# A change to a kernel

A Trainium2 kernel in raw Bass. Each change is traced through the code before it is run; then its result is given, and at the end why.

## The inputs

From the reference program:

~~~python
kernel_name = 'mk_vit_tower_cls_d1_tok_img256_r4_778c12'
~~~

The reference program's inputs, by name, type and shape:

~~~text
x: float32 [32, 1, 224, 224]
cls_tok: float32 [1, 1, 64]
L0_tok_W: float32 [64, 49]
L0_tok_b: float32 [64]
L0_tok_pos: float32 [1, 1024, 64]
L0_attn_dt: float32 [64, 16]
L0_attn_B_w: float32 [16, 64]
L0_attn_C_w: float32 [64, 16]
L0_attn_conv_w: float32 [64, 1, 4]
L0_attn_conv_b: float32 [64]
L0_attn_in_w: float32 [128, 64]
L0_attn_in_b: float32 [128]
L0_attn_out_w: float32 [64, 64]
L0_attn_out_b: float32 [64]
L0_attn_gamma: float32 [64]
L0_attn_beta: float32 [64]
L0_ffn_ln1_w: float32 [64]
L0_ffn_ln2_w: float32 [64]
L0_ffn_wq: float32 [64, 64]
L0_ffn_wk: float32 [32, 64]
L0_ffn_wv: float32 [32, 64]
L0_ffn_wo: float32 [64, 64]
L0_ffn_router_w: float32 [8, 64]
L0_ffn_w1: float32 [8, 170, 64]
L0_ffn_w2: float32 [8, 64, 170]
L0_ffn_w3: float32 [8, 170, 64]
~~~

## The kernel

This version passes the check below. Parts that the changes do not touch are left out, as marked.

~~~python
from contextlib import ExitStack
import concourse.bass as bass
from concourse import mybir
F32 = mybir.dt.float32
BF16 = mybir.dt.bfloat16
F16 = mybir.dt.float16
ALU = mybir.AluOpType
ACT = mybir.ActivationFunctionType
AX_X = mybir.AxisListType.X
P = 128
D = 64
IMG, PATCH = 224, 7
# ... lines 13 to 20 left out
NH, NKV, HD = 4, 2, 16
QK = (NH + NKV) * HD
TILES = 8
# ... lines 24 to 30 left out
    kind, e = UNITS[i]
    return e if kind == "e" else NE + e
def unit_rows(i):
    kind, e = UNITS[i]
# ... lines 35 to 40 left out
START = 8
# ... lines 42 to 58 left out
def shape_constants():
    import numpy as np
    c = np.zeros((P, C_END), np.float32)
# ... lines 62 to 101 left out
def lay_out(a):
    import numpy as np
    def both(w):
        n, m = w.shape
        out = np.zeros((2 * n, 2 * m), np.float32)
# ... lines 107 to 114 left out
    early = (np.zeros((P, EARLY_END), np.float32), EARLY)
    late = (np.zeros((P, LATE_END), np.float32), LATE)
    vec = np.zeros((P, 32), np.float32)
# ... lines 118 to 152 left out
    for name in ("w1", "w3"):
        w, raw = a["L0_ffn_" + name], np.zeros((P, SLOTS * P), np.float32)
# ... lines 155 to 169 left out
        def sb(name, cols, dt=F32):
            return ctx.enter_context(nc.sbuf_tensor(name, [P, cols], dt))
# ... lines 172 to 198 left out
        self.psum = ctx.enter_context(nc.psum_tensor("psum", [P, 8, 512], F32))
        self.bank = [self.psum[:, i, :] for i in range(8)]
# ... lines 201 to 214 left out
def mix_order(pairs):
    order = []
    for s in range(-2, pairs + QUAD + 1):
# ... lines 218 to 220 left out
        step = [("embed", s + 2), ("mean", s + 1), ("scale", s)]
        step += {0: [("decay", g)], 2: [("c", p + 2), ("out", p), ("out", p + 1), ("gated", p + 2), ("gated", p + 3),
                     ("take_out", p), ("take_out", p + 1)],
                 3: [("out", p + 2), ("out", p + 3), ("take_out", p + 2), ("take_out", p + 3)]}.get(back, [])
        step += [("res", s), ("xp", s), ("var", s + 1)]
        step += [("states", g)] if back == 1 else []
        step.append(("conv", s - 1))
        step += {0: [("scan", g)], 1: [("c", p), ("gated", p), ("gated", p + 1)]}.get(back, [])
        by_group = ("decay", "scan", "states")
        order += [(kind, x) for kind, x in step if 0 <= x < (pairs // QUAD if kind in by_group else pairs)]
        order += [("first", n) for n in FIRST_AT.get(s, ())]
    return order
FIRST_PRODUCTS = (1, 4, 8, 10, 15, 17, 20, 22)
def mix_slots(pairs):
    products = []
    for kind, x in mix_order(pairs):
        if kind in ("embed", "mean", "res", "xp", "var", "decay", "out"):
# ... lines 238 to 245 left out
    earlier = {key: products[u - 4] if u >= 4 else None for u, key in enumerate(products)}
    return slot, earlier
def mix(nc, chip, dram, images):
    pairs = images // 2
    h_dram, o_dram = dram["h"], dram["mixed"]
    order = mix_order(pairs)
    slot, earlier = mix_slots(pairs)
    with ExitStack() as ctx:
        def sem(name):
            return ctx.enter_context(nc.semaphore(name))
# ... lines 256 to 271 left out
        names = """embed_ready h_ready mean_ready xc_ready sq_ready var_ready log_ready rstd_ready u_ready
            res_ready gate_ready xp_summed xp_ready conv_steps xconv_ready dt_ready decay_ready b_ready
            scan_ready bx_ready states_ready carried_ready y_ready c_ready g_ready out_ready o_ready
            stats_ready""".split()
# ... lines 276 to 285 left out
        def _(sp):
# ... lines 287 to 296 left out
            for kind, p in order:
# ... lines 298 to 326 left out
        def _(act):
            act.wait_ge(early_loaded, 16)
            for kind, x in order:
# ... lines 330 to 374 left out
        def _(dve):
# ... lines 376 to 379 left out
            for kind, x in order:
# ... lines 381 to 387 left out
                elif kind == "mean":
# ... lines 389 to 391 left out
                    dve.tensor_tensor(halves(xc[x % H_RING][:, :]), halves(h[x % H_RING][:, 1:T]),
                                      product(("mean", x)), ALU.subtract).then_inc(s["xc_ready"], 1)
# ... lines 394 to 420 left out
                elif kind == "states":
# ... lines 422 to 424 left out
                    dve.tensor_tensor(states[:, 1:], states[:, 1:], scan[:, :], ALU.subtract).then_inc(s["y_ready"], 1)
# ... lines 426 to 445 left out
                elif kind == "first" and x in (2, 7, 12, 13, 14, 18, 19, 21, 23, 24, 25, 26):
                    dve.wait_ge(first, x - 1)
                    if x == 2:
                        ins = dve.tensor_tensor(f_xc, chip.pos[:, 0:1], one_column(1), ALU.subtract)
# ... lines 450 to 467 left out
        def _(pe):
# ... lines 469 to 471 left out
            def slot_free(key):
                if earlier[key] is not None:
                    kind, x = earlier[key]
# ... lines 475 to 493 left out
            for kind, x in order:
# ... lines 495 to 548 left out
def normalize(nc, chip, dram, images):
    turns = images // 4
    with ExitStack() as ctx:
        counts = []
        def sem(name):
            counts.append(ctx.enter_context(nc.semaphore(name)))
            return counts[-1]
# ... lines 556 to 561 left out
        own, both, spread, var = small("own", 2), small("both", 1), small("spread", 1), small("var", 1)
# ... lines 563 to 572 left out
        rows_loaded, cleared, prepared, peaks = sem("rows_loaded"), sem("n_cleared"), sem("prepared"), sem("peaks")
        names = """scaled_ready h_ready mean_ready xc_ready sq_ready var_ready log_ready rstd_ready
            log2_ready norms_ready z_ready hn_ready""".split()
        s = {name: sem("n_" + name) for name in names}
        bank = chip.bank
# ... lines 578 to 582 left out
        def _(sp):
# ... lines 584 to 586 left out
            def store(i):
# ... lines 588 to 604 left out
            for i in range(turns - 1):
# ... lines 606 to 608 left out
                store(i)
            store(turns - 1)
# ... lines 611 to 613 left out
        def _(pool):
            pool.memset(ones[:, :], 1.0).then_inc(cleared, 1)
        @block.tensor
        def _(pe):
# ... lines 618 to 627 left out
            for i in range(turns):
# ... lines 629 to 636 left out
                if i == 2:
                    pe.wait_ge(prepared, START + 13)
                    pe.transpose(bank[7][0:2, 0:P], largest[:, :], chip.const(C_IDENT)).then_inc(peaks, 1)
                    pe.wait_ge(cleared, START + 1)
# ... lines 641 to 676 left out
        def _(dve):
            def prepare(i):
# ... lines 679 to 684 left out
                elif i in (1, 2):
# ... lines 686 to 691 left out
                    dve.tensor_reduce(largest[:, k:k + 1], w[:, :], AX_X, ALU.max)
                    dve.tensor_reduce(smallest[:, k:k + 1], w[:, :], AX_X, ALU.min).then_inc(prepared, 1)
                    if k == 1:
# ... lines 695 to 698 left out
                        dve.tensor_reduce(peak[0:2, :], bank[7][0:2, 0:P], AX_X, ALU.max).then_inc(prepared, 1)
# ... lines 700 to 711 left out
                elif i in (4, 5):
# ... lines 713 to 717 left out
                    dve.scalar_tensor_tensor(to[:, half:], rows_of[k][:, :], by, to[:, 0:half], ALU.mult, ALU.subtract)\
# ... lines 719 to 723 left out
            dve.tensor_tensor(spread[:, :], own[:, 0:1], both[:, :], ALU.subtract).then_inc(batch, 1)
# ... lines 725 to 734 left out
            dve.tensor_tensor(chip.v("bn_b"), chip.v("beta"), both[:, :], ALU.subtract).then_inc(batch, 1)
            for i in range(turns):
# ... lines 737 to 741 left out
                for k in range(2):
                    dve.wait_ge(s["mean_ready"], START + n[k])
                    dve.tensor_tensor(thirds(xc[k][:, :]), thirds(h[k][:, :]), chip.thirds(3 * k), ALU.subtract)\
# ... lines 745 to 753 left out
HI, MID, LO = range(3)
Q_TERMS = (HI, HI, MID, HI, LO, MID)
K_TERMS = (HI, MID, HI, LO, HI, MID)
TERMS = len(Q_TERMS)
SPLIT = TERMS * HD
BIASED = SPLIT + 3
M_COLS = TILES * NH + 1
# ... lines 761 to 771 left out
    return [(c, j, max(lo, P * j), hi - max(lo, P * j))
            for c, (lo, hi) in enumerate(Q_CHUNKS) for j in range(9) if P * j < hi]
MAX_ITEMS = max_items()
SETS = prob_sets()
N_MAX, N_SETS = len(MAX_ITEMS), len(SETS)
DIAGONAL_SETS = [t for t, (c, j, _, _) in enumerate(SETS) if P * j >= Q_CHUNKS[c][0] and j < TILES]
def diagonal_alone(q):
    tile, _, heads, first, n, _ = MAX_ITEMS[q]
    return tile < TILES and heads == 1 and first + n == P * (tile + 1)
LAST_SET = [max(t for t, x in enumerate(SETS) if x[0] == c) for c in range(3)]
RING = 8
def value_groups():
    groups, first = [], 0
    for last in LAST_SET:
        while first <= last:
            alone = first == last
            groups.append([first] if alone else [first, first + 1])
            first = groups[-1][-1] + 1
    return groups
VALUE_GROUPS = value_groups()
def attention_tasks(images):
    tasks = {}
    def task(engine, key, cost, order, *after, lands=0.0):
        tasks[key] = (engine, cost, order, [x for x in after if x is not None], lands)
    def back(kind, m, x, per, n):
        at = m * per + x - n
        return (kind, *divmod(at, per)) if at >= 0 else None
    def earlier(kind, m, n, x=0):
        return (kind, m - n, x) if m >= n else None
# ... lines 801 to 808 stand in the diff
                 earlier("split", m, 1, 1) if c == 0 else None)
# ... lines 810 to 829 stand in the diff
            c, j, _, n = SETS[t]
            masked = 2 if P * j >= Q_CHUNKS[c][0] and j < TILES else 0
            for half in range(2):
                x = 2 * t + half
                task("pe", ("score", m, x), 0.02 + 2 * max(n * 0.00042, 0.06) , m + x / (2 * N_SETS),
                     ("place", m, 0) if x == 0 else None, back("exp", m, x, 2 * N_SETS, 2),
                     back("score", m, x, 2 * N_SETS, 1))
                ring = m * N_SETS + t - RING // 2
                freed = ("values", ring // N_SETS, group_of[ring % N_SETS]) if ring >= 0 else None
                task("act", ("exp", m, x), 0.15 + 2 * n * 0.00078, m + x / (2 * N_SETS), ("score", m, x), freed,
                     back("exp", m, x, 2 * N_SETS, 1))
                if masked:
                    task("pool", ("clear", m, x), 0.5, m + x / (2 * N_SETS) - 0.5, ("exp", m, x))
        for g, sets in enumerate(VALUE_GROUPS):
            c = SETS[sets[0]][0]
            first_of_chunk = SETS[sets[0]][1] == 0
            cost = 0.17 + sum(max(SETS[t][3] * 0.00181, 0.12) for t in sets)
            task("pe", ("values", m, g), cost, m + (sets[-1] + 2.5) / N_SETS, ("exp", m, 2 * sets[-1] + 1),
                 *[("clear", m, 2 * t + half) for t in sets if t in DIAGONAL_SETS for half in range(2)],
                 ("take_v", m, 0), back("gather", m, c, 3, 1) if first_of_chunk else None,
                 back("values", m, g, n_groups, 1))
        for c in range(3):
            w = Q_CHUNKS[c][1] - Q_CHUNKS[c][0]
            at = m + (LAST_SET[c] + 2.5) / N_SETS
            task("act", ("gather", m, c), 0.1 + w * 0.00083, at - 0.2, ("values", m, group_of[LAST_SET[c]]),
                 back("norm", m, c, 3, 1))
            task("dve", ("norm", m, c), 0.4 + w * 0.0042, at, ("gather", m, c), back("output", m, c, 3, 1))
# ... lines 857 to 863 stand in the diff
    tasks = attention_tasks(images)
    waiting = {key: len(x[3]) for key, x in tasks.items()}
    users = {}
    for key, x in tasks.items():
        for a in x[3]:
            users.setdefault(a, []).append(key)
    ready = {e: [] for e in ("pe", "dve", "act", "pool", "sp")}
    usable = {key: 0.0 for key in tasks}
    free = {e: 0.0 for e in ready}
    plan = {e: [] for e in ready}
    shared_reader, shared_free = None, 0.0
    for key, n in waiting.items():
        if n == 0:
            ready[tasks[key][0]].append(key)
    left = len(tasks)
    while left:
        best = None
        for e, keys in ready.items():
            for key in keys:
                start = max(free[e], usable[key])
                if key[0] in SHARED_READERS:
                    if shared_reader is not None:
                        continue
                    start = max(start, shared_free)
                rank = (start, tasks[key][2])
                if best is None or rank < best[0]:
                    best = (rank, e, key)
        (start, _), e, key = best
        _, cost, _, _, lands = tasks[key]
# ... lines 893 to 895 left out
        end = start + cost + (0.25 if e == "pe" else 0.15) + lands
# ... lines 897 to 902 left out
            waiting[user] -= 1
            if waiting[user] == 0:
                ready[tasks[user][0]].append(user)
        left -= 1
    return plan
def attend(nc, chip, dram, images):
    bank, psum = chip.bank, chip.psum
    dram["parts"] = nc.dram_tensor("scratch_parts", [2, QK, 3, TP], BF16, kind="Internal").ap()
    dram["shift"] = nc.dram_tensor("scratch_shift", [2, 3 * M_COLS, P], BF16, kind="Internal").ap()
    plan = attention_plan(images)
    shared_uses = [x for x in plan["pe"] if x[0] in SHARED_READERS]
    use_of = {x: n + 1 for n, x in enumerate(shared_uses)}
    with ExitStack() as ctx:
        counts = []
        def sem(name):
            counts.append(ctx.enter_context(nc.semaphore("a_" + name)))
            return counts[-1]
        def sb(name, cols, dt=F32):
            return ctx.enter_context(nc.sbuf_tensor("a_" + name, [P, cols], dt))
        hn = [sb(f"hn{k}", TP) for k in range(2)]
        z = [sb(f"z{k}", TP) for k in range(2)]
        by_cos, by_sin, qk = sb("by_cos", TP), sb("by_sin", TP), sb("qk", TP)
        rest = sb("rest", TP)
        parts = sb("parts", 3 * TP, BF16)
        flat = [sb(f"split{k}", (NH + NKV) * TP, BF16) for k in range(3)]
        split = [x[:, :].rearrange("p (h n) -> p h n", h=NH + NKV) for x in flat]
        values = [sb(f"values{k}", 9 * NKV * 32) for k in range(2)]
        v = [x[:, :].rearrange("p (t g c) -> p t g c", t=9, g=NKV) for x in values]
        probs = [sb(f"probs{r}", 2 * 384) for r in range(RING)]
# ... lines 932 to 938 stand in the diff
        unnormed, by_query, y = sb("unnormed", 384), sb("by_query", 384), sb("y", 384)
        den_recip = sb("den_recip", 384 // 32)
        x2 = sb("x2", TP)
        allowed, causal = [sb(f"allowed{k}", 512) for k in range(2)], sb("causal", 512)
        MAX_BANKS, SCORE_BANKS, SUM_BANK, SHARED_BANK = (0, 1), (2, 4), 6, 7
        shared, summed = bank[SHARED_BANK], bank[SUM_BANK]
        cleared = sem("cleared")
        hn_loaded = [sem(f"hn_loaded{k}") for k in range(2)]
        z_loaded = [sem(f"z_loaded{k}") for k in range(2)]
        shared_ready, shared_read = sem("shared_ready"), sem("shared_read")
        split_steps = sem("split_steps")
        parts_stored = sem("parts_stored")
        split_loaded = [sem(f"split_loaded{k}") for k in range(3)]
# ... lines 952 to 965 stand in the diff
        def _(sp):
            def load_hn(m):
                if m > 1:
                    sp.wait_ge(shared_ready, START + max(use_of["project", m - 2, 0], use_of["turn", m - 2, 5]))
                sp.dma_start(hn[m % 2][0:D, :], bass.AP(dram["hn"].tensor, m * D * TP, [[TP, D], [1, TP]]))\
                  .then_inc(hn_loaded[m % 2], 16)
            def load_z(m):
                if m > 1:
                    sp.wait_ge(shared_read, START + use_of["output", m - 2, 2])
                sp.dma_start(z[m % 2][0:D, :], bass.AP(dram["z"].tensor, m * D * TP, [[TP, D], [1, TP]]))\
                  .then_inc(z_loaded[m % 2], 16)
            def lay_out(m):
                if m > 2:
                    sp.wait_ge(scores, START + (m - 2) * 2 * N_SETS)
                if m > 1:
                    sp.wait_ge(split_loaded[(m - 2) % 3], START + ((m - 2) // 3 + 1) * SPLIT_DMAS)
                sp.wait_ge(split_steps, START + (m + 1) * NSPLIT)
                at, tensor = m % 2 * (QK * 3 * TP), dram["parts"].tensor
                sp.dma_start(bass.AP(tensor, at, [[3 * TP, QK], [1, 3 * TP]]), parts[0:QK, :]).then_inc(parts_stored, 16)
                sp.wait_ge(parts_stored, START + 16 * (m + 1))
                for t in range(TERMS):
                    rows = slice(HD * t, HD * (t + 1))
                    for first, n, term in ((0, NH, Q_TERMS[t]), (NH, NKV, K_TERMS[t])):
                        src = bass.AP(tensor, at + first * HD * 3 * TP + term * TP,
                                      [[3 * TP, HD], [HD * 3 * TP, n], [1, TP]])
                        sp.dma_start(split[m % 3][rows, first:first + n, :], src).then_inc(split_loaded[m % 3], 16)
            def place_shift(m):
                sp.wait_ge(shared_read, START + use_of["shift_rows", m, 0])
                at, tensor = m % 2 * (3 * M_COLS * P), dram["shift"].tensor
                sp.dma_start(bass.AP(tensor, at, [[P, 3 * M_COLS], [1, P]]), shift_row[0:3 * M_COLS, :])\
                  .then_inc(shift_stored, 16)
                sp.wait_ge(shift_stored, START + 16 * (m + 1))
                rows = slice(SPLIT, BIASED)
                sp.dma_start(split[m % 3][rows, 0:NH, 0:L], bass.AP(tensor, at, [[M_COLS * P, 3], [L, NH], [1, L]]))\
                  .then_inc(shift_placed[m % 3], 16)
                sp.dma_start(split[m % 3][rows, 0:NH, L:TP],
                             bass.AP(tensor, at + NH * L + 30, [[M_COLS * P, 3], [32, NH], [1, 2]]))\
                  .then_inc(shift_placed[m % 3], 16)
            def store_x2(m):
                sp.wait_ge(shared_read, START + use_of["output", m, 2])
                sp.dma_start(bass.AP(dram["x2"].tensor, m * D * TP, [[TP, D], [1, TP]]), x2[0:D, :])\
                  .then_inc(x2_stored, 16)
                sp.dma_start(bass.AP(dram["x2"].tensor, (images + m % 2) * D * TP + m // 2, [[TP, D], [1, 1]]),
                             x2[0:D, L:T], allow_slow_non_contiguous=True).then_inc(x2_stored, 16)
            sp.wait_ge(cleared, START + N_CLEARED)
            for kind, m, _ in plan["sp"]:
                if kind == "load_hn":
                    load_hn(m)
                elif kind == "load_z":
                    load_z(m)
                elif kind == "layout":
                    lay_out(m)
                elif kind == "place":
                    place_shift(m)
                elif kind == "store":
                    store_x2(m)
            sp.wait_ge(x2_stored, START + 32 * images)
        @block.gpsimd
        def _(pool):
            for k in range(2):
# ... lines 1026 to 1031 stand in the diff
            pool.wait_ge(cleared, START + N_CLEARED)
            p3 = parts[0:QK, :].rearrange("p (a n) -> p a n", a=3)
            def clear_later(m, x):
                t, half = divmod(x, 2)
# ... lines 1036 to 1045 stand in the diff
                elif x == 1:
                    pool.wait_ge(parts_stored, START + 16 * m)
                    pool.tensor_tensor(p3[:, HI, :], by_cos[0:QK, :], by_sin[0:QK, :], ALU.add).then_inc(split_steps, 1)
                elif x == 2:
                    pool.wait_ge(split_steps, START + m * NSPLIT + 2)
                    pool.tensor_tensor(rest[0:QK, :], qk[0:QK, :], p3[:, HI, :], ALU.subtract).then_inc(split_steps, 1)
                elif x == 3:
                    pool.tensor_tensor(p3[:, MID, :], qk[0:QK, :], p3[:, HI, :], ALU.subtract).then_inc(split_steps, 1)
                else:
                    pool.wait_ge(split_steps, START + m * NSPLIT + 4)
                    pool.tensor_tensor(p3[:, LO, :], rest[0:QK, :], p3[:, MID, :], ALU.subtract).then_inc(split_steps, 1)
        @block.scalar
        def _(act):
            act.wait_ge(cleared, START + N_CLEARED)
            def exponentials(m, x):
                t, half = divmod(x, 2)
                _, j, _, n = SETS[t]
                keys, at = P if j < TILES else 1, m * N_SETS + t
                if at >= RING // 2:
                    act.wait_ge(summed_sets, START + at - RING // 2 + 1)
                act.wait_ge(scores, START + 2 * m * N_SETS + x + 1)
                b = SCORE_BANKS[half]
                act.activation(pr[(2 * at + half) % RING][0:keys, :, 0:n], psum[0:keys, b:b + 2, 0:n], ACT.Exp,
                               scale=HD ** -0.5).then_inc(exps, 1)
            def take_v(m):
                act.wait_ge(shared_ready, START + use_of["project", m, 0])
                if m > 1:
                    act.wait_ge(summed_sets, START + (m - 1) * N_SETS)
                got = shared[:, 0:9 * NKV * HD].rearrange("p (t g c) -> p t g c", t=9, g=NKV)
# ... lines 1075 to 1077 left out
            def take_row(m):
                if m > 0:
                    act.wait_ge(shift_placed[(m - 1) % 3], START + ((m - 1) // 3 + 1) * SHIFT_DMAS)
                act.wait_ge(shared_ready, START + use_of["shift_rows", m, 0])
                act.activation(shift_row[0:3 * M_COLS, :], shared[:, :].bitcast(BF16)[0:3 * M_COLS, 0:P], ACT.Copy)\
                   .then_inc(shared_read, 1)
            def gather(m, c):
                w = Q_CHUNKS[c][1] - Q_CHUNKS[c][0]
                act.wait_ge(summed_sets, START + m * N_SETS + LAST_SET[c] + 1)
                act.wait_ge(turned, START + 3 * m + c)
                act.activation(unnormed[:, 0:w], summed[:, 0:w], ACT.Copy).then_inc(unnormed_ready, 1)
            for kind, m, x in plan["act"]:
                if kind == "exp":
                    exponentials(m, x)
                elif kind == "take_v":
                    take_v(m)
                elif kind == "take_row":
                    take_row(m)
                elif kind == "gather":
                    gather(m, x)
        @block.vector
        def _(dve):
            for k in range(2):
                dve.memset(hn[k][D:P, :], 0.0).then_inc(cleared, 1)
            for k in range(3):
                dve.memset(flat[k][SPLIT:P, NH * TP:], 1.0).then_inc(cleared, 1)
            dve.memset(causal[:, 0:512 - P], 0.0).then_inc(cleared, 1)
            dve.tensor_copy(causal[:, 512 - P:512], chip.const(C_MASK_Q)).then_inc(cleared, 1)
            dve.wait_ge(cleared, START + N_CLEARED)
            def take_turn(m, c):
                third, swapped = divmod(c, 2)
                to, table = (by_sin, C_SIN) if swapped else (by_cos, C_COS)
                cols = slice(third * THIRD, (third + 1) * THIRD)
                if c == 0 and m > 0:
                    dve.wait_ge(split_steps, START + (m - 1) * NSPLIT + 2)
                dve.wait_ge(shared_ready, START + use_of["turn", m, c])
                dve.tensor_tensor(to[0:QK, cols], shared[0:QK, 0:THIRD], chip.const(table, TP)[0:QK, cols], ALU.mult)\
                   .then_inc(shared_read, 1)
            def take_max(m, q):
# ... lines 1117 to 1122 stand in the diff
                    dve.tensor_tensor_reduce(allowed[at % 2][:, 0:n], got[:, 0:n], causal[:, 512 - n:512], 1.0, -3e38,
                                             ALU.add, ALU.max, mx[:, part, col:col + 1]).then_inc(max_taken, 1)
                elif tile < TILES:
                    dve.tensor_reduce(mx[:, part, col:col + (heads - 1) * TILES + 1:TILES],
                                      got[:, 0:heads * n].rearrange("p (h n) -> p h n", h=heads), AX_X, ALU.max)\
# ... lines 1128 to 1148 stand in the diff
                ratio = den_recip[:, 0:w // 32]
                dve.wait_ge(unnormed_ready, START + n + 1)
                dve.transpose(by_query[:, 0:w], unnormed[:, 0:w]).then_inc(turned, 1)
                dve.wait_ge(turned, START + n + 1)
                dve.reciprocal(ratio, by_query[:, HD:w:32]).then_inc(inverted, 1)
                dve.wait_ge(inverted, START + n + 1)
                dve.tensor_tensor(cells, cells, ratio.unsqueeze(2).to_broadcast([P, w // 32, 32]), ALU.mult)\
                   .then_inc(scaled, 1)
                dve.wait_ge(scaled, START + n + 1)
                if n > 0:
                    dve.wait_ge(shared_ready, START + use_of["output", (n - 1) // 3, (n - 1) % 3])
                dve.transpose(y[:, 0:w], by_query[:, 0:w]).then_inc(y_ready, 1)
            def add_residual(m, c):
                lo, hi = Q_CHUNKS[c]
                dve.wait_ge(shared_ready, START + use_of["output", m, c])
                if c == 0:
                    dve.wait_ge(z_loaded[m % 2], START + (m // 2 + 1) * 16)
                    dve.wait_ge(x2_stored, START + m * 32)
                dve.tensor_tensor(x2[0:D, lo:hi], z[m % 2][0:D, lo:hi], shared[0:D, 0:hi - lo], ALU.add)\
                   .then_inc(shared_read, 1)
            for kind, m, x in plan["dve"]:
                if kind == "turned":
                    take_turn(m, x)
# ... lines 1172 to 1178 stand in the diff
                    add_residual(m, x)
        @block.tensor
        def _(pe):
            pe.wait_ge(cleared, START + N_CLEARED)
            def turn(m, c):
                third, swapped = divmod(c, 2)
                if c == 0:
                    pe.wait_ge(hn_loaded[m % 2], START + (m // 2 + 1) * 16)
                pe.matmul(shared[0:QK, 0:THIRD], (chip.qk_swapped if swapped else chip.qk_w)[:, :],
                          hn[m % 2][:, third * THIRD:(third + 1) * THIRD], start=True, stop=True)\
                  .then_inc(shared_ready, 1)
            def project_v(m):
                pe.wait_ge(hn_loaded[m % 2], START + (m // 2 + 1) * 16)
                n = NKV * HD
                for t in range(9):
                    keys = P if t < TILES else 2
                    ins = pe.matmul(shared[0:keys, t * n:(t + 1) * n], hn[m % 2][:, t * P:t * P + keys],
                                    chip.v_w[:, :], start=True, stop=True)
                ins.then_inc(shared_ready, 1)
            def turn_shift(m):
                pe.wait_ge(shift_steps, START + (m + 1) * NSHIFT)
                pe.transpose(shared[:, :].bitcast(BF16)[0:3 * M_COLS, 0:P], shift_parts[:, :], chip.ident16[:, :])\
                  .then_inc(shared_ready, 1)
            def output(m, c):
                w = Q_CHUNKS[c][1] - Q_CHUNKS[c][0]
                pe.wait_ge(y_ready, START + 3 * m + c + 1)
                pe.matmul(shared[0:D, 0:w], chip.o_w[:, :], y[:, 0:w], start=True, stop=True).then_inc(shared_ready, 1)
            def score_for_max(m, q):
                tile, h, heads, first, n, _ = MAX_ITEMS[q]
                x, at = split[m % 3], m * N_MAX + q
                if q == 0:
                    pe.wait_ge(split_loaded[m % 3], START + (m // 3 + 1) * SPLIT_DMAS)
# ... lines 1211 to 1226 left out
            def score(m, s):
                t, half = divmod(s, 2)
                c, j, first, n = SETS[t]
                keys, x, at = P if j < TILES else 1, split[m % 3], 2 * m * N_SETS + s
                if s == 0:
                    pe.wait_ge(shift_placed[m % 3], START + (m // 3 + 1) * SHIFT_DMAS)
# ... lines 1233 to 1239 left out
            def weigh_values(m, t):
# ... lines 1241 to 1244 left out
                if t == 0:
                    pe.wait_ge(shared_read, START + use_of["project", m, 0])
                last, at = t in LAST_SET, 2 * (m * N_SETS + t)
                for h in range(NH):
# ... lines 1249 to 1252 left out
                    ins = pe.matmul(summed[32 * h:32 * (h + 1), first - lo:hi - lo], v[m % 2][:, j, h // 2, :],
                                    pr[(at + h // 2) % RING][:, h % 2, 0:n], start=j == 0, stop=last)
                ins.then_inc(summed_sets, 1)
            for kind, m, x in plan["pe"]:
                if (kind, m, x) in use_of and use_of[kind, m, x] > 1:
                    pe.wait_ge(shared_read, START + use_of[kind, m, x] - 1)
                if kind == "score":
                    score(m, x)
                elif kind == "values":
# ... lines 1262 to 1265 left out
                elif kind == "turn":
                    turn(m, x)
                elif kind == "project":
                    project_v(m)
                elif kind == "shift_rows":
# ... lines 1271 to 1303 left out
def experts_order():
    ahead = {10: ("square", 0), 12: ("mean", 0), 13: ("mean", 1), 16: ("norm", 0), 18: ("flat", 0), 19: ("split", 0),
             20: ("split", 1), 22: ("route", 0), 23: ("choose", 0), 27: ("exponents", 0), 42: ("turn_weights", 0)}
    ahead.update({28 + x: ("choose", x) for x in range(1, CHOICES)})
    order = []
    for x in range(AHEAD_STEPS, Y + AHEAD_STEPS):
        order += step_events(x)
        if x in ahead:
            order.append(ahead[x])
    return order
# ... lines 1314 to 1316 left out
E_PROLOGUE = [("square", 0), ("mean", 0), ("mean", 1), ("norm", 0), ("flat", 0), ("split", 0),
              ("split", 1), ("route", 0), ("choose", 0), ("exponents", 0)]
# ... lines 1319 to 1323 left out
def route_and_mix_experts(nc, chip, dram, images):
    bank = chip.bank
# ... lines 1326 to 1330 left out
    with ExitStack() as ctx:
        counts = []
        def sem(name):
            counts.append(ctx.enter_context(nc.semaphore("e_" + name)))
            return counts[-1]
        def sb(name, cols, dt=F32):
            return ctx.enter_context(nc.sbuf_tensor("e_" + name, [P, cols], dt))
# ... lines 1338 to 1354 left out
        cleared = sem("cleared")
        loaded = [sem(f"loaded{k}") for k in range(2)]
        stored = [sem(f"stored{k}") for k in range(2)]
        shared_ready, shared_read = sem("shared_ready"), sem("shared_read")
# ... lines 1359 to 1374 left out
        def use(n, step):
            return n * len(E_SHARED) + (len(E_PROLOGUE_SHARED) + E_SHARED.index(step) + 1)
        def use_first(step):
            return E_PROLOGUE_SHARED.index(step) + 1
# ... lines 1379 to 1425 left out
        def _(pool):
            pool.memset(wparts[:, :], 0.0).then_inc(cleared, 1)
# ... lines 1428 to 1447 left out
        def _(act):
            act.wait_ge(cleared, START + 1)
            def prepare(kind, n, slot, times, at):
# ... lines 1451 to 1461 left out
                else:
                    act.wait_ge(shared_ready, START + at)
# ... lines 1464 to 1471 left out
            def take_spread(n, g, at):
                act.wait_ge(shared_ready, START + at)
# ... lines 1474 to 1503 left out
        def _(dve):
            dve.wait_ge(cleared, START + 1)
# ... lines 1506 to 1510 left out
            def choose(pair, x, at):
# ... lines 1512 to 1516 left out
                if x == 0:
                    raw = shared[:, 0:GR * NE].rearrange("p (g e) -> p g e", e=NE)
                    dve.wait_ge(shared_ready, START + at)
                    then(dve.tensor_reduce(best[:, :], raw, AX_X, ALU.max))
                    dve.wait_ge(chosen, START + before + 1)
                    dve.wait_ge(exp_ready, START + pair)
                    dve.tensor_tensor(lg, raw, to_all(best), ALU.subtract).then_inc(shared_read, 1)
                    return
                dve.wait_ge(chosen, START + before)
                if x == 1:
                    dve.wait_ge(exp_ready, START + pair + 1)
                    then(dve.tensor_reduce(per_group[:, :], pb, AX_X, ALU.add))
                    then(dve.reciprocal(per_group[:, :], per_group[:, :]), 2)
                elif x == 2:
                    then(dve.tensor_tensor(pb, pb, to_all(per_group), ALU.mult))
                    then(dve.tensor_reduce(best[:, :], pb, AX_X, ALU.max), 2)
# ... lines 1533 to 1535 left out
                elif x == 4:
                    then(dve.tensor_reduce(per_group[:, :], oh, AX_X, ALU.max))
                    then(dve.tensor_tensor(oh, oh, to_all(per_group), ALU.is_equal), 2)
                elif x == 5:
                    then(dve.scalar_tensor_tensor(second[:, :], one_hot[:, :], -2.0, prob[:, :], ALU.mult, ALU.add))
                    then(dve.tensor_reduce(best2[:, :], sc, AX_X, ALU.max), 2)
# ... lines 1542 to 1544 left out
                elif x == 7:
                    then(dve.tensor_reduce(per_group[:, :], ot, AX_X, ALU.max))
# ... lines 1547 to 1556 left out
                elif x == 11:
                    then(dve.tensor_tensor(left, w, parts[:, :, 0, 0:16], ALU.subtract))
                    then(dve.tensor_copy(parts[:, :, 1, 0:16], left), 2)
                else:
                    then(dve.tensor_tensor(left, left, parts[:, :, 1, 0:16], ALU.subtract))
                    then(dve.tensor_copy(parts[:, :, 2, 0:16], left), 2)
            def prepare(kind, x, pair, slot, at):
                if kind == "mean":
                    dve.wait_ge(shared_ready, START + at)
# ... lines 1566 to 1575 left out
                else:
                    dve.wait_ge(flat_ready, START + pair * 3 + 2)
                    dve.scalar_tensor_tensor(low[:, :], flat[:, :], X_SCALE, high[:, :], ALU.mult, ALU.subtract)\
# ... lines 1579 to 1595 left out
            for kind, x in E_PROLOGUE:
                if kind in ("mean", "flat", "split"):
# ... lines 1598 to 1604 left out
            for i in range(turns):
                for k in range(2):
                    n = 2 * i + k
                    for kind, x in E_ORDER:
# ... lines 1609 to 1618 left out
                        elif kind in ("mean", "flat", "split"):
# ... lines 1620 to 1632 left out
            dve.tensor_reduce(added[0][:, 0:TW], weighed[0][:, 0:PAIRS * TW].rearrange("p (g n) -> p n g", g=PAIRS),
                              AX_X, ALU.add).then_inc(tail_weighed, 1)
# ... lines 1635 to 1640 left out
        def _(pe):
            pe.wait_ge(cleared, START + 1)
            def step(kind, x, slot, at, pair):
                pe.wait_ge(shared_read, START + at - 1)
                if kind == "mean":
                    pe.wait_ge(squared, START + pair + 1)
                    pe.matmul(shared[:, :], chip.mean, cut(squares, x), start=True, stop=True)\
                      .then_inc(shared_ready, 1)
                elif kind == "route":
# ... lines 1650 to 1653 left out
                    ins.then_inc(shared_ready, 1)
                elif kind == "turn_weights":
# ... lines 1656 to 1659 left out
                    ins.then_inc(shared_ready, 1)
            def spread_out(g, slot, at):
# ... lines 1662 to 1665 left out
                pe.matmul(shared[:, :], chip.spread16[0:96, col:col + P], cut(turned[slot], c)[0:96],
                          start=True, stop=True).then_inc(shared_ready, 1)
# ... lines 1668 to 1726 left out
            for kind, x in E_PROLOGUE:
                if kind in ("mean", "route", "turn_weights"):
                    step(kind, x, 0, use_first((kind, x)), 0)
# ... lines 1730 to 1735 left out
            for i in range(turns):
                for k in range(2):
                    n = 2 * i + k
                    for kind, x in E_ORDER:
# ... lines 1740 to 1752 left out
                        elif kind in ("mean", "route", "turn_weights"):
                            step(kind, x, (k + 1) % 2, use(n, (kind, x)), n + 1)
# ... lines 1755 to 1798 left out
def build(nc, dram):
    images = 2 * dram["patches"].shape[0]
    for name, n in (("h", 0), ("mixed", 0), ("h2", 2), ("z", 1), ("hn", AHEAD), ("x2", 2)):
        dram[name] = nc.dram_tensor("scratch_" + name, [images + n, D, TP], F32, kind="Internal").ap()
# ... lines 1803 to 1808 left out
def kernel(**inputs):
# ... lines 1810 to 1814 left out
    dram = {name: nc.dram_tensor(name, a.shape, mybir.dt.from_np(a.dtype), kind="ExternalInput").ap()
            for name, a in arrays.items()}
    images = 2 * arrays["patches"].shape[0]
    dram["out"] = nc.dram_tensor("out", (images // 2, 2, D, T), F32, kind="ExternalOutput").ap()
# ... lines 1819 to 1821 left out
~~~

## The check

Each version is built for the chip and then run in the instruction-level simulator with its race detector on. The run must end, and the outputs must be finite and agree with the reference within bounds. A version can fail by a data race, a semaphore race, a deadlock, NaN or inf, wrong values, a read of memory that it has not written, or a refusal by the build. The simulator fills memory that was never written with NaN and refuses most reads of bytes that still belong to an earlier tile.

## Change 1, to the kernel above

~~~diff
--- before.py
+++ after.py
@@ -801,8 +801,8 @@
     group_of = {t: g for g, sets in enumerate(VALUE_GROUPS) for t in sets}
     n_groups, last = len(VALUE_GROUPS), N_SETS - 1
     for m in range(images):
-        task("sp", ("load_hn", m, 0), 0.1, m - 3.0, earlier("project", m, 2), earlier("turn", m, 2, 5), lands=5.0)
-        task("sp", ("load_z", m, 0), 0.1, m - 1.0, earlier("residual", m, 2, 2), lands=5.0)
+        task("sp", ("load_hn", m, 0), 0.5, m - 3.0, earlier("project", m, 2), earlier("turn", m, 2, 5), lands=5.0)
+        task("sp", ("load_z", m, 0), 0.6, m - 1.0, earlier("residual", m, 2, 2), lands=5.0)
         for c in range(6):
             task("pe", ("turn", m, c), 0.62, m - 2.75 + c / 9, ("load_hn", m, 0), back("turned", m, c, 6, 1))
             task("dve", ("turned", m, c), 0.43, m - 2.75 + c / 9, ("turn", m, c), back("turned", m, c, 6, 1),
@@ -810,20 +810,21 @@
         for step in range(5):
             task("pool", ("split", m, step), 2.3, m - 1.9 + step / 10,
                  ("split", m, step - 1) if step else ("turned", m, 5), earlier("split", m, 1, 4), earlier("layout", m, 1))
-        task("sp", ("layout", m, 0), 6.0, m - 1.6, ("split", m, 4), earlier("score", m, 3, 2 * N_SETS - 1), lands=6.0)
-        task("pe", ("project", m, 0), 2.5, m - 0.9, ("load_hn", m, 0), earlier("values", m, 2, n_groups - 1))
+        task("sp", ("layout", m, 0), 10.0, m - 3.5, ("split", m, 4), earlier("score", m, 3, 2 * N_SETS - 1), lands=6.0)
+        task("pe", ("project", m, 0), 2.7, m - 0.9, ("load_hn", m, 0), earlier("values", m, 2, n_groups - 1))
         task("act", ("take_v", m, 0), 0.8, m - 0.9, ("project", m, 0))
         for q in range(N_MAX):
             _, _, heads, _, n, _ = MAX_ITEMS[q]
             masks = 0 if diagonal_alone(q) or q >= N_MAX - 3 else heads
             tile = MAX_ITEMS[q][0]
             cols = n if tile == TILES else heads * n
-            order = m - 1.1 + 0.9 * q / N_MAX
+            order = m - 1.3 + 0.9 * q / N_MAX
             task("pe", ("max", m, q), 0.03 + cols * 0.00042 + 0.06 * masks, order, ("layout", m, 0),
                  back("take", m, q, N_MAX, 2), back("max", m, q, N_MAX, 1))
             task("dve", ("take", m, q), 0.08 + cols * 0.00104, order, ("max", m, q), back("take", m, q, N_MAX, 1))
-        task("dve", ("shift", m, 0), 1.6, m - 0.5, ("take", m, N_MAX - 1), earlier("shift_rows", m, 1))
-        task("pe", ("shift_rows", m, 0), 0.15, m - 0.9, ("shift", m, 0))
+        task("dve", ("shift", m, 0), 0.3, m - 2.0, ("take", m, N_MAX - 1), earlier("split_shift", m, 1))
+        task("pool", ("split_shift", m, 0), 1.2, m - 3.0, ("shift", m, 0), earlier("shift_rows", m, 1))
+        task("pe", ("shift_rows", m, 0), 0.15, m - 0.9, ("split_shift", m, 0))
         task("act", ("take_row", m, 0), 0.25, m - 0.9, ("shift_rows", m, 0), earlier("place", m, 1))
         task("sp", ("place", m, 0), 2.6, m - 0.9, ("take_row", m, 0), lands=3.0)
         for t in range(N_SETS):
@@ -857,7 +858,7 @@
             task("pe", ("output", m, c), 0.05 + w * 0.00175, at, ("norm", m, c), back("output", m, c, 3, 1))
             task("dve", ("residual", m, c), 0.06 + w * 0.00105, at, ("output", m, c),
                  ("load_z", m, 0) if c == 0 else None, earlier("store", m, 1) if c == 0 else None)
-        task("sp", ("store", m, 0), 0.2, m + 1.0, ("residual", m, 2), lands=3.5)
+        task("sp", ("store", m, 0), 1.7, m + 1.0, ("residual", m, 2), lands=3.5)
     return tasks
 SHARED_READERS = {"turn": "turned", "output": "residual", "project": "take_v", "shift_rows": "take_row"}
 def attention_plan(images):
@@ -932,7 +933,7 @@
         pr = [x[:, :].rearrange("p (h n) -> p h n", h=2) for x in probs]
         maxima = sb("maxima", 3 * M_COLS)
         mx = maxima[:, :].rearrange("p (a m) -> p a m", a=3)
-        shift, shift_rest = sb("shift", M_COLS), sb("shift_rest", M_COLS)
+        shift, shift_down, shift_rest, zeros = (sb(x, M_COLS) for x in ("shift", "shift_down", "shift_rest", "zeros"))
         shift_parts = sb("shift_parts", 3 * M_COLS, BF16)
         sp3 = shift_parts[:, :].rearrange("p (a m) -> p a m", a=3)
         shift_row = sb("shift_row", P, BF16)
@@ -952,14 +953,14 @@
         shift_stored = sem("shift_stored")
         shift_placed = [sem(f"shift_placed{k}") for k in range(3)]
         max_scores, max_taken = sem("max_scores"), sem("max_taken")
-        shift_steps = sem("shift_steps")
+        shift_taken, shift_steps = sem("shift_taken"), sem("shift_steps")
         scores, exps, summed_sets = sem("scores"), sem("exps"), sem("summed_sets")
         cut = sem("cut")
         unnormed_ready = sem("unnormed_ready")
         turned, inverted, scaled = sem("turned"), sem("inverted"), sem("scaled")
         y_ready = sem("y_ready")
         x2_stored = sem("x2_stored")
-        NSPLIT, NSHIFT, SHIFT_DMAS, SPLIT_DMAS, N_CLEARED = 5, 5, 2 * 16, 2 * TERMS * 16, 14
+        NSPLIT, NSHIFT, SHIFT_DMAS, SPLIT_DMAS, N_CLEARED = 5, 5, 2 * 16, 2 * TERMS * 16, 15
         start_counts(nc, counts)
         block = ctx.enter_context(nc.Block())
         @block.sync
@@ -1026,6 +1027,7 @@
                 pool.memset(values[k][:, 0:TILES * NKV * 32], 1.0).then_inc(cleared, 1)
                 pool.memset(values[k][:, TILES * NKV * 32:], 0.0).then_inc(cleared, 1)
             pool.memset(maxima[:, :], -3e38).then_inc(cleared, 1)
+            pool.memset(zeros[:, :], 0.0).then_inc(cleared, 1)
             pool.wait_ge(cleared, START + N_CLEARED - 2)
             for k in range(2):
                 pool.memset(values[k][0:1, TILES * NKV * 32:], 1.0).then_inc(cleared, 1)
@@ -1036,10 +1038,24 @@
                 pool.wait_ge(exps, START + 2 * m * N_SETS + x + 1)
                 block_of = pr[(2 * m * N_SETS + x) % RING][:, :, 0:P]
                 pool.affine_select(block_of, block_of, [[0, 2], [1, P]], ALU.is_ge, nothing, 0, -1).then_inc(cut, 1)
+            def split_shift(m):
+                step = m * NSHIFT
+                pool.wait_ge(shift_taken, START + m + 1)
+                if m > 0:
+                    pool.wait_ge(shared_ready, START + use_of["shift_rows", m - 1, 0])
+                pool.tensor_tensor(shift_down[:, :], zeros[:, :], shift[:, :], ALU.subtract).then_inc(shift_steps, 1)
+                pool.tensor_tensor(sp3[:, HI, :], zeros[:, :], shift[:, :], ALU.subtract).then_inc(shift_steps, 1)
+                pool.wait_ge(shift_steps, START + step + 2)
+                pool.tensor_tensor(shift_rest[:, :], shift_down[:, :], sp3[:, HI, :], ALU.subtract).then_inc(shift_steps, 1)
+                pool.tensor_tensor(sp3[:, MID, :], shift_down[:, :], sp3[:, HI, :], ALU.subtract).then_inc(shift_steps, 1)
+                pool.wait_ge(shift_steps, START + step + 4)
+                pool.tensor_tensor(sp3[:, LO, :], shift_rest[:, :], sp3[:, MID, :], ALU.subtract).then_inc(shift_steps, 1)
             nothing = pool.to_reg(0.0)
             for kind, m, x in plan["pool"]:
                 if kind == "clear":
                     clear_later(m, x)
+                elif kind == "split_shift":
+                    split_shift(m)
                 elif x == 0:
                     pool.wait_ge(shared_read, START + use_of["turn", m, 5])
                     pool.tensor_tensor(qk[0:QK, :], by_cos[0:QK, :], by_sin[0:QK, :], ALU.add).then_inc(split_steps, 1)
@@ -1117,6 +1133,8 @@
                 tile, h, heads, _, n, part = MAX_ITEMS[q]
                 at = m * N_MAX + q
                 got = bank[MAX_BANKS[at % 2]]
+                if q == 0 and m > 0:
+                    dve.wait_ge(shift_taken, START + m)
                 dve.wait_ge(max_scores, START + at + 1)
                 col = h * TILES + tile
                 if diagonal_alone(q):
@@ -1128,21 +1146,11 @@
                        .then_inc(max_taken, 1)
                 else:
                     dve.tensor_reduce(mx[:, part, M_COLS - 1:M_COLS], got[:, 0:n], AX_X, ALU.max).then_inc(max_taken, 1)
-            def split_shift(m):
-                step = m * NSHIFT
+            def take_shift(m):
                 dve.wait_ge(max_taken, START + (m + 1) * N_MAX)
                 if m > 0:
-                    dve.wait_ge(shared_ready, START + use_of["shift_rows", m - 1, 0])
-                dve.tensor_reduce(shift[:, :], mx.rearrange("p a m -> p m a"), AX_X, ALU.max).then_inc(shift_steps, 1)
-                dve.wait_ge(shift_steps, START + step + 1)
-                dve.tensor_scalar(sp3[:, HI, :], shift[:, :], -1.0, None, ALU.mult).then_inc(shift_steps, 1)
-                dve.wait_ge(shift_steps, START + step + 2)
-                dve.scalar_tensor_tensor(shift_rest[:, :], shift[:, :], -1.0, sp3[:, HI, :], ALU.mult, ALU.subtract)\
-                   .then_inc(shift_steps, 1)
-                dve.wait_ge(shift_steps, START + step + 3)
-                dve.tensor_copy(sp3[:, MID, :], shift_rest[:, :]).then_inc(shift_steps, 1)
-                dve.wait_ge(shift_steps, START + step + 4)
-                dve.tensor_tensor(sp3[:, LO, :], shift_rest[:, :], sp3[:, MID, :], ALU.subtract).then_inc(shift_steps, 1)
+                    dve.wait_ge(shift_steps, START + m * NSHIFT)
+                dve.tensor_reduce(shift[:, :], mx.rearrange("p a m -> p m a"), AX_X, ALU.max).then_inc(shift_taken, 1)
             def normalize_chunk(m, c):
                 n, w = 3 * m + c, -(-(Q_CHUNKS[c][1] - Q_CHUNKS[c][0]) // 32) * 32
                 cells = by_query[:, 0:w].rearrange("p (b r) -> p b r", r=32)
@@ -1172,7 +1180,7 @@
                 elif kind == "take":
                     take_max(m, x)
                 elif kind == "shift":
-                    split_shift(m)
+                    take_shift(m)
                 elif kind == "norm":
                     normalize_chunk(m, x)
                 elif kind == "residual":
~~~

### Trace

1. Hunks in order.
 - `load_hn` and `load_z` planner costs rise.
 - `layout` cost becomes 10.0 and its order m-3.5. `project` costs 2.7 and `max`/`take` order becomes m-1.3+.
 - `shift` on dve costs 0.3, order m-2.0, after `split_shift` m-1. New pool task `split_shift`; `shift_rows` now depends on it.
 - `store` costs 1.7.
 - New SBUF tensors `shift_down` and `zeros`, each [128, 33] fp32.
 - New semaphore `shift_taken`; N_CLEARED goes from 14 to 15.
 - Pool memset of `zeros`.
 - Pool `split_shift(m)`: five tensor_tensor instructions incrementing `shift_steps`.
 - `take_max` waits on `shift_taken` at q=0, m>0.
 - dve `take_shift` replaces the old five-instruction `split_shift`.
 - dve dispatch renamed.

2. Clear count. Pool: 2 x 2 on `values`, 1 on `maxima`, 1 on `zeros` = 6, then 2 late ones = 8. dve: hn 2, flat 3, causal 2 = 7. The total is 15. The pool's middle wait, `START + N_CLEARED - 2`, is 13 = 6 + 7, exactly everything but the two late memsets. Pool then waits for 15 before any plan item, so `zeros` has landed before it is read. The count closes.

3. Pool body for m=0, with shift_steps counted from START. It waits shift_taken 1, given by the dve reduce that writes `shift`. Instruction 1 writes `shift_down`, giving 1; instruction 2 writes HI, giving 2. Neither reads the other. `wait_ge(shift_steps, START + step + 2)` needs both completions. Instruction 3 writes `shift_rest`, giving 3, and instruction 4 writes MID, giving 4; both read `shift_down` and HI, already complete. The wait for 4 precedes LO, which reads `shift_rest` and MID and gives 5. No read on the pool lacks a completion wait.

4. Arithmetic. 0 - shift equals shift times -1. HI is its bf16 rounding. `shift_rest` is fp32 (-shift - HI). MID is the same fp32 difference rounded to bf16, as the old tensor_copy of the rest gave. LO is unchanged. Every operand is in SBUF, and pool tensor_tensor with a bf16 output is already used for `p3`. Values hold.

5. Does m=1 overwrite bytes still in use? Pool waits shared_ready at `use_of["shift_rows", 0, 0]`. PE's `turn_shift(0)` waited for shift_steps 5, and its increment is on the transpose itself. Hence LO of image 0, MID's read of `shift_down` and PE's read of `shift_parts` are all complete. A middle m=5 waits steps 27 and 29 and finishes at 30; PE waits for 30. The last image has the same form with no successor.

6. `shift` itself: dve writes it for m after `wait_ge(shift_steps, START + m * NSHIFT)`; at m=1 that is 5, so the pool's reads of image 0 are over. Could later increments satisfy that wait too early? Pool's sixth increment needs shift_taken 2, which comes from this very reduce, so only image 0's five exist at that point. No ambiguity.

7. `mx`: the old dve chain ordered the maxima read before the next image's takes, and that chain is gone. The replacement is `if q == 0 and m > 0: dve.wait_ge(shift_taken, START + m)`. For m=1 the value 1 comes from `take_shift(0)`. The read-then-overwrite hazard is closed. `take_shift` still waits `max_taken` at (m+1)*N_MAX, covering RAW.

8. Can that new wait hang dve? The task `take(m,0)` lists `max(m,0)` and `take(m-1,last)`, not `shift(m-1)`. If the plan placed take(m,0) first, dve would wait on its own later instruction. Ranking is (start, order). Both become available after take(m-1,last); take has the extra dependency on max, while shift also needs split_shift(m-2). With that one done, shift's start is no later than take's, and on a tie its order, (m-1)-2.0 = m-3.0, beats m-1.3. The remaining question is whether split_shift(m-2) can be late.

9. split_shift(m-2) needs shift(m-2) and shift_rows(m-3). max(m,0) needs layout(m), which needs score(m-3,last), which needs place(m-3), thus shift_rows(m-3): done well before. shift(m-2) precedes the whole run of take(m-1,*) by the same argument, starting from image 0, which has no predecessor. The pool's longest job is 2.3 and split_shift's order m-3.0 beats `split`'s m-1.9, so it fits inside that run of takes. The lines setting `usable` are left out, but the printed cost model leaves wide margin. No inversion is visible.

10. Other waits against the plan, now that costs move the order. Pool's shared_ready wait is matched by `earlier("shift_rows", m, 1)`. dve's shift_steps wait is matched by `earlier("split_shift", m, 1)`. `lay_out` waits are matched by split(m,4), score(m-3,last) and sp's own earlier layouts. `load_hn` matches project and turn of m-2; `load_z` matches residual m-2; `place` matches take_row; pool step x==1 matches layout m-1. `exp` is freed by `values`. A plan order consistent with these edges cannot cycle.

11. Pool order with `clear`: each clear depends on its exp, and exps are serial, so availability rises with x and the order keys rise too. The `cut` sequence is preserved. Dispatch: `elif kind == "split_shift"` stands before `elif x == 0`, so x=0 of the new kind does not fall into the qk step.

12. Earlier layout: layout(m) overwrites split[m%3] only after scores of m-3; PE runs max(m-3) before those scores. parts DRAM slot m%2 is guarded by split_loaded of m-2, and `parts` itself by parts_stored. `place` runs on sp in sequence and touches rows 96 to 98 only, apart from the layout rows 0 to 95.

13. Removed dve waits: shared_ready of shift_rows m-1 and steps +1 to +4. They guarded only `shift`, `shift_rest` and `shift_parts`, which are now covered by steps 3, 5 and 6. take_turn and add_residual carry their own waits. normalize_chunk's `by_query` overwrite after the prior transpose's read has `output`, which waits `y_ready`, put between them by the plan. Space grows by 264 bytes per partition and one semaphore.

14. Weighing: the riskiest new access is the next image's write of `mx` by `take_max`, closed by the `shift_taken` wait; its companion risk is a self-wait if the planner inverts shift and take, which the ranking argues against. No fault was found on the printed lines, so a pass is expected, with deadlock the leading alternative.

Verdict before the run: it passes the check (chance of passing: 87 in 100).

### Result

The version passed the check. It also gave the right result on a Trainium2 chip.

## Why change 1 passed

A near version failed with a data race:

~~~text
PsumBankConflict: PSUM bank conflict (core 0): DVE WRITE(psum) and the earlier PE WRITE(psum) both use PSUM bank 6, partitions 0-31, and nothing orders them: the earlier instruction is PE instruction #605 and engine DVE is only synchronized with PE instructions through #591.
Prior Instruction I-13412 :  PE Matmult wait:S[a_exps]>=17 out=[dt.float32@psum_set+3072:[[4096, 32], [1, 384]]] in=[dt.float32@a_probs0_set:[[768, 128], [1, 384]], dt.float32@a_values0_set+64:[[576, 128], [1, 32]]] start_tensor_calc=False stop_tensor_calc=False tile_size=(128, 32) tile_position=(0, 0) 
[cut]
~~~

From that version to this one (the hunks that bear on the fault; 5 others are left out):

~~~diff
--- before.py
+++ after.py
@@ -933,14 +934,14 @@
         maxima = sb("maxima", 3 * M_COLS)
         mx = maxima[:, :].rearrange("p (a m) -> p a m", a=3)
+        shift, shift_down, shift_rest, zeros = (sb(x, M_COLS) for x in ("shift", "shift_down", "shift_rest", "zeros"))
         shift_parts = sb("shift_parts", 3 * M_COLS, BF16)
         sp3 = shift_parts[:, :].rearrange("p (a m) -> p a m", a=3)
         shift_row = sb("shift_row", P, BF16)
         unnormed, by_query, y = sb("unnormed", 384), sb("by_query", 384), sb("y", 384)
+        den_recip = sb("den_recip", 384 // 32)
         x2 = sb("x2", TP)
         allowed, causal = [sb(f"allowed{k}", 512) for k in range(2)], sb("causal", 512)
         MAX_BANKS, SCORE_BANKS, SUM_BANK, SHARED_BANK = (0, 1), (2, 4), 6, 7
         shared, summed = bank[SHARED_BANK], bank[SUM_BANK]
-        spare = summed[:, 384:512]
-        shift, shift_rest, den_recip = spare[:, 0:M_COLS], spare[:, M_COLS:2 * M_COLS], spare[:, 96:96 + 384 // 32]
         cleared = sem("cleared")
         hn_loaded = [sem(f"hn_loaded{k}") for k in range(2)]
@@ -1037,8 +1039,22 @@
                 block_of = pr[(2 * m * N_SETS + x) % RING][:, :, 0:P]
                 pool.affine_select(block_of, block_of, [[0, 2], [1, P]], ALU.is_ge, nothing, 0, -1).then_inc(cut, 1)
+            def split_shift(m):
+                step = m * NSHIFT
+                pool.wait_ge(shift_taken, START + m + 1)
+                if m > 0:
+                    pool.wait_ge(shared_ready, START + use_of["shift_rows", m - 1, 0])
+                pool.tensor_tensor(shift_down[:, :], zeros[:, :], shift[:, :], ALU.subtract).then_inc(shift_steps, 1)
+                pool.tensor_tensor(sp3[:, HI, :], zeros[:, :], shift[:, :], ALU.subtract).then_inc(shift_steps, 1)
+                pool.wait_ge(shift_steps, START + step + 2)
+                pool.tensor_tensor(shift_rest[:, :], shift_down[:, :], sp3[:, HI, :], ALU.subtract).then_inc(shift_steps, 1)
+                pool.tensor_tensor(sp3[:, MID, :], shift_down[:, :], sp3[:, HI, :], ALU.subtract).then_inc(shift_steps, 1)
+                pool.wait_ge(shift_steps, START + step + 4)
+                pool.tensor_tensor(sp3[:, LO, :], shift_rest[:, :], sp3[:, MID, :], ALU.subtract).then_inc(shift_steps, 1)
             nothing = pool.to_reg(0.0)
             for kind, m, x in plan["pool"]:
                 if kind == "clear":
                     clear_later(m, x)
+                elif kind == "split_shift":
+                    split_shift(m)
                 elif x == 0:
                     pool.wait_ge(shared_read, START + use_of["turn", m, 5])
@@ -1118,4 +1134,6 @@
                 at = m * N_MAX + q
                 got = bank[MAX_BANKS[at % 2]]
+                if q == 0 and m > 0:
+                    dve.wait_ge(shift_taken, START + m)
                 dve.wait_ge(max_scores, START + at + 1)
                 col = h * TILES + tile
@@ -1129,19 +1147,9 @@
                 else:
                     dve.tensor_reduce(mx[:, part, M_COLS - 1:M_COLS], got[:, 0:n], AX_X, ALU.max).then_inc(max_taken, 1)
-            def split_shift(m):
-                step = m * NSHIFT
+            def take_shift(m):
                 dve.wait_ge(max_taken, START + (m + 1) * N_MAX)
                 if m > 0:
-                    dve.wait_ge(shared_ready, START + use_of["shift_rows", m - 1, 0])
-                dve.tensor_reduce(shift[:, :], mx.rearrange("p a m -> p m a"), AX_X, ALU.max).then_inc(shift_steps, 1)
-                dve.wait_ge(shift_steps, START + step + 1)
-                dve.tensor_scalar(sp3[:, HI, :], shift[:, :], -1.0, None, ALU.mult).then_inc(shift_steps, 1)
-                dve.wait_ge(shift_steps, START + step + 2)
-                dve.scalar_tensor_tensor(shift_rest[:, :], shift[:, :], -1.0, sp3[:, HI, :], ALU.mult, ALU.subtract)\
-                   .then_inc(shift_steps, 1)
-                dve.wait_ge(shift_steps, START + step + 3)
-                dve.tensor_copy(sp3[:, MID, :], shift_rest[:, :]).then_inc(shift_steps, 1)
-                dve.wait_ge(shift_steps, START + step + 4)
-                dve.tensor_tensor(sp3[:, LO, :], shift_rest[:, :], sp3[:, MID, :], ALU.subtract).then_inc(shift_steps, 1)
+                    dve.wait_ge(shift_steps, START + m * NSHIFT)
+                dve.tensor_reduce(shift[:, :], mx.rearrange("p a m -> p m a"), AX_X, ALU.max).then_inc(shift_taken, 1)
             def normalize_chunk(m, c):
                 n, w = 3 * m + c, -(-(Q_CHUNKS[c][1] - Q_CHUNKS[c][0]) // 32) * 32
~~~

The most breakable place is where the shift values live. The change keeps them in SBUF: `shift, shift_down, shift_rest, zeros = (sb(x, M_COLS) ...)`, with `den_recip = sb(...)` beside it. The near version put `shift`, `shift_rest` and `den_recip` into `spare = summed[:, 384:512]`, the unused columns of bank 6.

PE writes value sums into that bank: the message's matmul starts at psum element 3072 = 6 x 512 and covers columns 0 to 383. The columns are disjoint, but the PSUM page makes the hazard bank x quadrant, not address, and the checker names bank 6, partitions 0-31. DVE was synchronized with PE only through #591, and the matmul is #605. The message does not name the DVE instruction. It may be a write of `shift` or `shift_rest`, since the old `split_shift` has no wait of its own on the value matmuls. It may equally be the write of `den_recip`, which follows the gather of its own chunk but has no wait on the next chunk's value matmuls. All three lay in `spare`.

With these tiles in SBUF, that conflict cannot arise, and Pool, which has no PSUM access, may read `shift`. The moved split is ordered by `pool.wait_ge(shift_taken, START + m + 1)` and `dve.wait_ge(shift_steps, START + m * NSHIFT)`. The next image's overwrite of `mx` is held by `dve.wait_ge(shift_taken, START + m)`.

The trace in hindsight. The forecast was right. Steps 3 and 5 to 7 decided it by closing Pool's reads, reuse of `shift` and `shift_parts`, and the overwrite of `mx`. Step 4's "Every operand is in SBUF" covers `shift` and `shift_rest`; it says nothing of `den_recip`, and bank 6 was not examined.

Step 13 is false in "They guarded only `shift`, `shift_rest` and `shift_parts`": the removed wait for `step + 1` also showed that the reduce had finished reading `mx`, as step 7 says.

Steps 8 and 9 estimated the planner's order with the `usable` lines left out; the run that ended settles that doubt for the tested plan. Step 13 left `by_query` resting on `output`, which the plan puts between the prior transpose's read and the overwrite; the check flagged nothing there, and the separate chip run gave the right result.

To carry over. When scratch tiles move between PSUM and SBUF, or work on them moves to another engine, check who else uses the same PSUM bank and quadrant, even at disjoint columns. For each removed wait, list every buffer whose read it completed.
